# A change to a kernel

A Trainium2 kernel in raw Bass. Each change is traced through the code before it is run; then its result is given, and at the end why.

## The inputs

From the reference program:

~~~python
kernel_name = 'mk_sandwich_d1_jaxref_r2_a8ec8b'
~~~

The reference program's inputs, by name, type and shape:

~~~text
L0_attn_x: float32 [8, 2048, 512]
L0_attn_Wq: float32 [512, 512]
L0_attn_bq: float32 [512]
L0_attn_Wk: float32 [512, 512]
L0_attn_bk: float32 [512]
L0_attn_Wv: float32 [512, 512]
L0_attn_bv: float32 [512]
L0_attn_Wo: float32 [512, 512]
L0_attn_bo: float32 [512]
L0_ffn_attn_mask: bool [2048, 2048]
L0_ffn_Wg: float32 [512, 16]
L0_ffn_Wq: float32 [16, 512, 64]
L0_ffn_bq: float32 [16, 64]
L0_ffn_Wkv: float32 [16, 512, 128]
L0_ffn_bkv: float32 [16, 128]
L0_ffn_Wo: float32 [16, 64, 512]
L0_ffn_bo: float32 [512]
L0_ffn_ln_g: float32 [512]
L0_ffn_ln_b: float32 [512]
~~~

## The kernel

This version passes the check below. Parts that the changes do not touch are left out, as marked.

~~~python
from contextlib import ExitStack
import concourse.bass as bass
from concourse import mybir
F32 = mybir.dt.float32
F32R = mybir.dt.float32r
ALU = mybir.AluOpType
ACT = mybir.ActivationFunctionType
AX = mybir.AxisListType
P = 128
B, S, E = 8, 2048, 512
H = 16
D = E // H
EC = E // P
NT = B * S // P
NV = NT // 2
EPS = 1e-5
SCALE = 1.0 / float(D) ** 0.5
OFF = -float(2 ** 100)
DMA = 16
def fused(nc, xa, xt, xr, wq, wk, wv, wo, wq0, wk0, wv0, bq, bk, bv, bo, ln_g, ln_b, v_d, x_d, out):
    with ExitStack() as ctx:
        def sb(name, shape, dt=F32):
            return ctx.enter_context(nc.sbuf_tensor(name, shape, dt))
        def sem(name):
            return ctx.enter_context(nc.semaphore(name))
        def bank(name):
            return ctx.enter_context(nc.psum_tensor(name, [P, E], F32))
# ... lines 28 to 35 left out
        g_row = sb("g_row", [P, E])
        b_row = sb("b_row", [P, E])
# ... lines 38 to 40 left out
        x_t = [sb(f"x_t{i}", [P, 2, EC, P]) for i in range(2)]
# ... lines 42 to 49 left out
        p_bd = sb("p_bd", [P, 2, 2, E])
# ... lines 51 to 53 left out
        pT = [sb(f"pT{i}", [P, 16, 32]) for i in range(2)]
# ... lines 55 to 60 left out
        x1 = sb("x1", [P, 3, 2, E])
        z = sb("z", [P, 2, E])
        o_sb = sb("o_sb", [P, 2, 2, E])
        st = {k: sb(f"st{k}", [P, 2, 6]) for k in "XABC"}
        mv = {k: sb(f"mv{k}", [P, 2, 2]) for k in "ABC"}
        ve = {k: sb(f"ve{k}", [P, 2]) for k in "XABC"}
        rs = {k: sb(f"rs{k}", [P, 2, 2]) for k in "ABC"}
        nm = {k: sb(f"nm{k}", [P, 2]) for k in "ABC"}
        sh = {k: sb(f"sh{k}", [P, 2, 2]) for k in "ABC"}
        last_st = {k: sb(f"last_st{k}", [P, 2, 6]) for k in "ABC"}
        last_mv = {k: sb(f"last_mv{k}", [P, 2, 2]) for k in "ABC"}
        last_ve = {k: sb(f"last_ve{k}", [P, 2]) for k in "ABC"}
        last_rs = {k: sb(f"last_rs{k}", [P, 2]) for k in "ABC"}
        last_nm = {k: sb(f"last_nm{k}", [P, 1]) for k in "AC"}
        last_sh = {k: sb(f"last_sh{k}", [P, 1]) for k in "AC"}
        ps_v, ps_k, ps_q, ps_y = bank("ps_v"), bank("ps_k"), bank("ps_q"), bank("ps_y")
        ps_s = ctx.enter_context(nc.psum_tensor("ps_s", [P, 2, E], F32))
        ps_o = ctx.enter_context(nc.psum_tensor("ps_o", [P, 2, E], F32))
# ... lines 79 to 83 left out
        w_split = sem("w_split")
# ... lines 85 to 93 left out
        stats_done = {k: sem(f"stats_done{k}") for k in "XABC"}
        aggr_done = {k: sem(f"aggr_done{k}") for k in "XABC"}
        var_done = {k: sem(f"var_done{k}") for k in "XABC"}
        root_done = {k: sem(f"root_done{k}") for k in "XABC"}
        minus_done = {k: sem(f"minus_done{k}") for k in "ABC"}
        shift_done = {k: sem(f"shift_done{k}") for k in "ABC"}
# ... lines 100 to 115 left out
        o_ready = sem("o_ready")
# ... lines 117 to 123 left out
        p_moved = [sem(f"p_moved{i}") for i in range(2)]
# ... lines 125 to 130 left out
        pT_done = sem("pT_done")
# ... lines 132 to 135 left out
        lnx_done = sem("lnx_done")
        zg_done = sem("zg_done")
        z_done = sem("z_done")
        lnz_done = sem("lnz_done")
        out_done = sem("out_done")
        stored = [sem(f"stored{i}") for i in range(2)]
        last_stats = {k: sem(f"last_stats{k}") for k in "ABC"}
        last_aggr = {k: sem(f"last_aggr{k}") for k in "ABC"}
        last_var = {k: sem(f"last_var{k}") for k in "ABC"}
        last_root = {k: sem(f"last_root{k}") for k in "ABC"}
        last_minus = {k: sem(f"last_minus{k}") for k in "AC"}
        last_shift = {k: sem(f"last_shift{k}") for k in "AC"}
        lean_done = sem("lean_done")
        last_out = [sem(f"last_out{i}") for i in range(2)]
        raw = {"k": x1[:, 0:2, :, :].rearrange("p a b e -> p (a b) e"), "q": res[:, :, :, :].rearrange("p a b e -> p (a b) e"),
               "v": o_sb[:, :, :, :].rearrange("p a b e -> p (a b) e")}
        raw["o"] = raw["k"]
        w_0 = {"k": z[:, 0, :], "q": z[:, 1, :], "v": v_key[0][:, :, :].rearrange("p r d -> p (r d)")}
        w_b = {"k": x1[0:1, 2, 0, :], "q": x1[0:1, 2, 1, :], "v": v_key[1][0:1, :, :].rearrange("p r d -> p (r d)")}
        order = "kqvo"
        last_z, last_o = x_in[0], x_in[1]
        halves = (slice(0, 2), slice(2, 4))
        k_bank, q_bank, v_bank = {1: ps_o[:, 0, :]}, {1: ps_o[:, 1, :]}, {1: ps_y[:, :]}
        def tile(t):
            return 0 <= t < NT
        def pair(v):
            return 0 <= v < NV
        block = ctx.enter_context(nc.Block())
        @block.sync
        def _(sp):
# ... lines 166 to 169 left out
            def load_r(v):
                sp.dma_start(res[:, v % 2, :, :], xr[v]).then_inc(r_loaded[v % 2], DMA)
# ... lines 172 to 176 left out
            def rows_of(v):
                sp.wait_ge(root_done["X"], v + 1)
                if v >= 4:
                    sp.wait_ge(mr_loaded[v % 2], DMA * (v // 2 - 1))
                sp.dma_start(x_d[v % 2], mr[v % 3][:, 0:2, :].rearrange("p k j -> p (k j)")).then_inc(mr_stored[v % 2], DMA)
                sp.wait_ge(mr_stored[v % 2], DMA * (v // 2))
                if v >= 3:
                    sp.wait_ge(dev_put, 2 * (v - 1))
                sp.dma_start(mr_row[v % 2][:, :, :, :].rearrange("p n k j -> p (n k j)"),
                             x_d[v % 2].rearrange("(a p) q -> a (p q)", a=1).broadcast_to([P, 4 * P])
                             ).then_inc(mr_loaded[v % 2], DMA)
            def keys_out(t):
                sp.wait_ge(kT_done, t + 1)
                if t >= 2:
                    sp.wait_ge(s_ready, t - 1)
                else:
                    sp.wait_ge(k_zeroed, 1)
                for g in range(4):
                    rows = slice(32 * g, 32 * g + 32)
                    sp.dma_start(k_bd[rows, t % 2, g % 2, :], kT[t % 2][rows, :, :].rearrange("p n h -> p (n h)")
                                 ).then_inc(k_moved[t % 2], DMA)
            def values_back(t):
                sp.wait_ge(v_stored[t % 2], DMA * (t // 2 + 1))
                if t >= 2:
                    sp.wait_ge(o_ready, t - 1)
                sp.dma_start(v_key[t % 2][:, :, :],
                             v_d[t % 2].rearrange("(r w) (h d) -> (w h) r d", w=8, d=D)).then_inc(v_moved[t % 2], DMA)
            def next_x(v):
                sp.wait_ge(stats_done["X"], 2 * (v - 1))
                load_x(v)
            def next_xt(v):
                if v == 2:
                    sp.wait_ge(first_low, 1)
                sp.wait_ge(xlo_done, 2 * v - 3)
                load_xt(v)
            def store(v):
                sp.wait_ge(out_done, 2 * (v + 1))
                sp.dma_start(out[v], o_sb[:, v % 2, :, :]).then_inc(stored[v % 2], DMA)
# ... lines 215 to 227 left out
            load_xt(1)
            sp.wait_ge(stats_done["X"], 2)
            load_x(2)
            sp.wait_ge(w_split, 2)
            load_half("o", wo, 0)
            load_half("o", wo, 1)
            keys_out(0)
            keys_out(1)
            values_back(0)
            next_xt(2)
            keys_out(2)
            rows_of(2)
            values_back(1)
            sp.dma_start(bo_row[:, :], bo.rearrange("(a f) -> a f", a=1).broadcast_to([P, E])).then_inc(b_loaded, DMA)
            next_x(3)
            sp.dma_start(g_row[:, :], ln_g.rearrange("(a f) -> a f", a=1).broadcast_to([P, E])).then_inc(b_loaded, DMA)
            sp.dma_start(b_row[:, :], ln_b.rearrange("(a f) -> a f", a=1).broadcast_to([P, E])).then_inc(b_loaded, DMA)
            keys_out(3)
            values_back(2)
            sp.wait_ge(w_split, 4)
            load_r(0)
            load_r(1)
            next_x(4)
            next_xt(3)
            rows_of(3)
            for s in range(4, NT - 2):
                values_back(s - 1)
                if s % 2 == 0:
# ... lines 256 to 277 left out
            store(NV - 4)
            values_back(NT - 2)
            keys_out(NT - 1)
            sp.wait_ge(x1_done, 2 * (NV - 2))
            load_r(NV - 1)
            values_back(NT - 1)
            store(NV - 3)
            for j in range(2):
                sp.wait_ge(out_done, 2 * (NV - 2) + j + 1)
                sp.dma_start(out[NV - 2][:, j, :], o_sb[:, 0, j, :]).then_inc(stored[0], DMA)
            for j in range(2):
                sp.wait_ge(last_out[j], 1)
# ... lines 290 to 293 left out
        def _(pool):
            def root(k, v, scale=1.0, eps=EPS):
                pool.wait_ge(aggr_done[k], 2 * (v + 1))
                nc.gpsimd.tensor_scalar(ve[k][:, :], mv[k][:, :, 1], scale, eps, ALU.mult, ALU.add).then_inc(var_done[k], 1)
                pool.wait_ge(var_done[k], v + 1)
                nc.gpsimd.tensor_tensor(rs[k][:, v % 2, :], ve[k][:, :], minus_half[:, :], ALU.pow).then_inc(root_done[k], 1)
# ... lines 300 to 315 left out
            def x_low(t):
                pool.wait_ge(xhi_done, t + 1)
                nc.gpsimd.tensor_tensor(xT_lo[t % 2][:, :, :], x_t[t // 2 % 2][:, t % 2, :, :],
                                        xT_hi[t % 2][:, :, :].bitcast(F32), ALU.subtract).then_inc(xlo_done, 1)
            def low_o(i):
                pool.wait_ge(w_cast, 6 + i + 1)
                nc.gpsimd.tensor_tensor(wo_lo[:, halves[i], :], raw["o"][:, halves[i], :], wo_hi[:, halves[i], :].bitcast(F32),
                                        ALU.subtract).then_inc(w_split, 1)
            def x1_add(v, j):
                pool.wait_ge(lny_done, 2 * v + j + 1)
                nc.gpsimd.tensor_tensor(x1[:, v % 3, j, :], x1[:, v % 3, j, :], res[:, v % 2, j, :], ALU.add).then_inc(x1_done, 1)
            def z_add(v, j):
                pool.wait_ge(zg_done, 2 * v + j + 1)
                nc.gpsimd.tensor_tensor(z[:, j, :], z[:, j, :], b_row[:, :], ALU.add).then_inc(z_done, 1)
            def out_add(v, j):
                pool.wait_ge(lnz_done, 2 * v + j + 1)
                nc.gpsimd.tensor_tensor(o_sb[:, v % 2, j, :], o_sb[:, v % 2, j, :], x1[:, v % 3, j, :], ALU.add).then_inc(out_done, 1)
            def last_pow(k, j, scale=1.0, eps=EPS):
                pool.wait_ge(last_aggr[k], j + 1)
                nc.gpsimd.tensor_scalar(last_ve[k][:, j:j + 1], last_mv[k][:, j, 1:2], scale, eps, ALU.mult, ALU.add
                                        ).then_inc(last_var[k], 1)
                pool.wait_ge(last_var[k], j + 1)
                nc.gpsimd.tensor_tensor(last_rs[k][:, j:j + 1], last_ve[k][:, j:j + 1], minus_half[:, 0:1], ALU.pow
                                        ).then_inc(last_root[k], 1)
            def normalise(t):
                pool.wait_ge(inv_done, t + 1)
                nc.gpsimd.tensor_tensor(probs[t % 2][:, :, :, :].rearrange("p i u k -> p (i u) k"),
                                        probs[t % 2][:, :, :, :].rearrange("p i u k -> p (i u) k"),
                                        inv[t % 2][:, :, :].rearrange("p i u -> p (i u)").unsqueeze(2).to_broadcast([P, 32, H]),
                                        ALU.mult).then_inc(norm_done, 1)
            nc.gpsimd.memset(minus_half[:, :], -0.5).then_inc(consts, 1)
            for i, power in enumerate((0.5, -0.5, -1.0)):
                nc.gpsimd.memset(x_powers[:, i, :], power).then_inc(consts, 1)
# ... lines 349 to 410 left out
                        out_add(v, j)
            normalise(NT - 2)
            root("B", NV - 3, 1.0 + EPS, EPS * EPS)
            for j in range(2):
                z_add(NV - 3, j)
            normalise(NT - 1)
            root("C", NV - 3)
            for j in range(2):
                out_add(NV - 3, j)
            root("A", NV - 2)
            pool.wait_ge(r_loaded[0], DMA * (NV // 2))
            pool.wait_ge(r_loaded[1], DMA * (NV // 2))
            last_pow("A", 0)
            for j in range(2):
                x1_add(NV - 2, j)
            x1_add(NV - 1, 0)
            root("B", NV - 2, 1.0 + EPS, EPS * EPS)
            last_pow("B", 0, 1.0 + EPS, EPS * EPS)
            last_pow("A", 1)
            root("C", NV - 2)
            last_pow("B", 1, 1.0 + EPS, EPS * EPS)
            last_pow("C", 0)
            out_add(NV - 2, 0)
            last_pow("C", 1)
            out_add(NV - 2, 1)
            pool.wait_ge(lnz_done, 2 * NV - 1)
            nc.gpsimd.tensor_tensor(last_o[:, 0, :], last_o[:, 0, :], x1[:, (NV - 1) % 3, 0, :], ALU.add).then_inc(last_out[0], 1)
        @block.vector
        def _(dve):
            def moments(k, v):
                dve.wait_ge(stats_done[k], 2 * (v + 1))
                if v:
                    dve.wait_ge(minus_done[k], v)
                    dve.wait_ge(var_done[k], v)
                for j in range(2):
                    nc.vector.bn_aggr(mv[k][:, j, :], st[k][:, j, :]).then_inc(aggr_done[k], 1)
            def x_moments(v):
                if v:
                    dve.wait_ge(x_loaded[v % 2], DMA * ((v + 1) // 2))
                    dve.wait_ge(aggr_done["X"], 2 * v)
                for j in range(2):
                    if v == 0:
                        dve.wait_ge(x_first[j], DMA)
                    nc.vector.bn_stats(st["X"][:, j, :], x_in[v % 2][:, j, :]).then_inc(stats_done["X"], 1)
                dve.wait_ge(stats_done["X"], 2 * (v + 1))
                if v >= 3:
                    dve.wait_ge(vtok_done, 2 * (v - 2))
                if v >= 5:
                    dve.wait_ge(mr_stored[(v + 1) % 2], DMA * ((v - 3) // 2))
                for j in range(2):
                    nc.vector.bn_aggr(mr[v % 3][:, 0:2, j], st["X"][:, j, :]).then_inc(aggr_done["X"], 1)
# ... lines 462 to 476 left out
            def k_turn(t):
                dve.wait_ge(k_ready, t + 1)
                if t >= 2:
                    dve.wait_ge(k_moved[t % 2], 4 * DMA * (t // 2))
                nc.vector.transpose(kT[t % 2][:, :, :].rearrange("p n h -> p h n"),
                                    k_bank.get(t, ps_k[:, :]).rearrange("p (h d) -> p h d", d=D)).then_inc(kT_done, 1)
            def q_turn(t):
                dve.wait_ge(q_put, t + 1)
                if t >= 2:
                    dve.wait_ge(s_ready, t - 1)
                nc.vector.transpose(qT[t % 2][:, :, :].rearrange("p n h -> p h n"),
                                    q_sb[:, :].rearrange("p (h d) -> p h d", d=D)).then_inc(qT_done, 1)
            def y_in(t):
                v = t // 2
                dve.wait_ge(y_ready, t + 1)
                if t == 0:
                    dve.wait_ge(b_loaded, 3 * DMA)
                if v >= 3:
                    dve.wait_ge(out_done, 2 * (v - 3) + t % 2 + 1)
                nc.vector.tensor_tensor(x1[:, v % 3, t % 2, :], ps_y[:, :], bo_row[:, :], ALU.add).then_inc(y_done, 1)
            def y_stats(t):
                v = t // 2
                dve.wait_ge(y_done, t + 1)
                if v:
                    dve.wait_ge(aggr_done["A"], 2 * v)
                nc.vector.bn_stats(st["A"][:, t % 2, :], x1[:, v % 3, t % 2, :]).then_inc(stats_done["A"], 1)
                if t % 2 == 1:
                    moments("A", v)
            def less_top(t):
                scores = ps_s[:, :, 0:E // 2].rearrange("p r (i k) -> p r i k", k=H)
                tops = top[:, :, :].rearrange("p (r i) u -> p r (i u)", r=2)
                dve.wait_ge(s_ready, t + 1)
                nc.vector.tensor_reduce(tops, scores, AX.X, ALU.max).then_inc(top_done, 1)
                dve.wait_ge(top_done, t + 1)
                nc.vector.tensor_tensor(probs[t % 2][:, :, :, :].rearrange("p (r i) u k -> p r (i u) k", r=2), scores,
                                        tops.unsqueeze(3).to_broadcast([P, 2, 16, H]), ALU.subtract).then_inc(sub_done, 1)
            def weigh(t):
                dve.wait_ge(exp_done, t + 1)
                nc.vector.tensor_reduce(total[:, :, :].rearrange("p i u -> p (i u)"),
                                        probs[t % 2][:, :, :, :].rearrange("p i u k -> p (i u) k"), AX.X, ALU.add
                                        ).then_inc(total_done, 1)
                dve.wait_ge(total_done, 2 * t + 1)
                nc.vector.reciprocal(total[:, :, :], total[:, :, :]).then_inc(total_done, 1)
                dve.wait_ge(total_done, 2 * t + 2)
                nc.vector.tensor_tensor(inv[t % 2][:, :, :], total[:, :, :], own[:, :].unsqueeze(1).to_broadcast([P, 16, 2]),
                                        ALU.mult).then_inc(inv_done, 1)
            def p_turn(t):
                dve.wait_ge(norm_done, t + 1)
                if t >= 2:
                    dve.wait_ge(p_moved[t % 2], 4 * DMA * (t // 2))
                nc.vector.transpose(pT[t % 2][:, :, :], probs[t % 2][:, :, :, :].rearrange("p i u k -> p i (u k)")
                                    ).then_inc(pT_done, 1)
            def o_low(t):
                dve.wait_ge(ohi_done, t + 1)
                nc.vector.tensor_tensor(oT_lo[t % 2][:, :, :].rearrange("p a (r n) -> p r a n", r=2),
                                        ps_o[:, :, 0:E // 2].rearrange("p r (a n) -> p r a n", a=EC),
                                        oT_hi[t % 2][:, :, :].rearrange("p a (r n) -> p r a n", r=2).bitcast(F32),
                                        ALU.subtract).then_inc(olo_done, 1)
            def x1_stats(v):
                for j in range(2):
                    dve.wait_ge(x1_done, 2 * v + j + 1)
                    if v:
                        dve.wait_ge(aggr_done["B"], 2 * v)
                    nc.vector.bn_stats(st["B"][:, j, :], x1[:, v % 3, j, :]).then_inc(stats_done["B"], 1)
                moments("B", v)
            def z_stats(v):
                for j in range(2):
                    dve.wait_ge(z_done, 2 * v + j + 1)
                    if v:
                        dve.wait_ge(aggr_done["C"], 2 * v)
                    nc.vector.bn_stats(st["C"][:, j, :], z[:, j, :]).then_inc(stats_done["C"], 1)
                moments("C", v)
            def z_scale(v):
                for j in range(2):
                    dve.wait_ge(lnx_done, 2 * v + j + 1)
                    nc.vector.tensor_tensor(z[:, j, :], z[:, j, :], g_row[:, :], ALU.mult).then_inc(zg_done, 1)
            def last_moments(k, j, src):
                nc.vector.bn_stats(last_st[k][:, j, :], src).then_inc(last_stats[k], 1)
                dve.wait_ge(last_stats[k], j + 1)
                nc.vector.bn_aggr(last_mv[k][:, j, :], last_st[k][:, j, :]).then_inc(last_aggr[k], 1)
            def last_scale(j):
                dve.wait_ge(last_aggr["B"], j + 1)
                nc.vector.scalar_tensor_tensor(last_z[:, j, :], x1[:, (NV - 1) % 3, j, :], last_mv["B"][:, j, 0:1], g_row[:, :],
                                               ALU.subtract, ALU.mult).then_inc(zg_done, 1)
            def last_bias(j):
                dve.wait_ge(zg_done, 2 * NV - 1 + j)
                dve.wait_ge(last_root["B"], j + 1)
                nc.vector.scalar_tensor_tensor(last_z[:, j, :], last_z[:, j, :], last_rs["B"][:, j:j + 1], b_row[:, :],
                                               ALU.mult, ALU.add).then_inc(z_done, 1)
            x_moments(0)
            dve.wait_ge(consts, 9)
            nc.vector.tensor_reduce(own[:, :], block_of[:, :, :].rearrange("p c u -> p u c"), AX.X, ALU.add).then_inc(own_done, 1)
            dve.wait_ge(own_done, 1)
            even_out("k", 0)
# ... lines 571 to 610 left out
            for s in range(4, NT - 1):
# ... lines 612 to 614 left out
                weigh(s - 1)
                k_turn(s)
                p_turn(s - 1)
                o_low(s - 2)
                v = (s - 5) // 2
                if s % 2 == 1 and pair(v):
                    x1_stats(v)
# ... lines 622 to 624 left out
                v = (s + 4) // 2
                if s % 2 == 0 and v < NV:
                    x_moments(v)
                q_turn(s)
                v = (s - 5) // 2
                if s % 2 == 1 and pair(v):
                    z_scale(v)
            less_top(NT - 2)
            x1_stats(NV - 3)
            weigh(NT - 2)
            k_turn(NT - 1)
            p_turn(NT - 2)
            o_low(NT - 3)
            z_scale(NV - 3)
            q_turn(NT - 1)
            y_in(NT - 4)
            y_stats(NT - 4)
            less_top(NT - 1)
            weigh(NT - 1)
            z_stats(NV - 3)
            p_turn(NT - 1)
            o_low(NT - 2)
            y_in(NT - 3)
            y_stats(NT - 3)
            y_in(NT - 2)
            dve.wait_ge(y_done, NT - 1)
            last_moments("A", 0, x1[:, (NV - 1) % 3, 0, :])
            o_low(NT - 1)
            x1_stats(NV - 2)
            for j in range(2):
                dve.wait_ge(aggr_done["B"], 2 * (NV - 2) + j + 1)
                nc.vector.scalar_tensor_tensor(z[:, j, :], x1[:, (NV - 2) % 3, j, :], mv["B"][:, j, 0:1], g_row[:, :],
                                               ALU.subtract, ALU.mult).then_inc(zg_done, 1)
            y_in(NT - 1)
            dve.wait_ge(y_done, NT)
            last_moments("A", 1, x1[:, (NV - 1) % 3, 1, :])
            for j in range(2):
                dve.wait_ge(zg_done, 2 * (NV - 2) + j + 1)
                dve.wait_ge(root_done["B"], NV - 1)
                nc.vector.scalar_tensor_tensor(z[:, j, :], z[:, j, :], rs["B"][:, (NV - 2) % 2, j:j + 1], b_row[:, :],
                                               ALU.mult, ALU.add).then_inc(z_done, 1)
            dve.wait_ge(x1_done, 2 * NV - 1)
            last_moments("B", 0, x1[:, (NV - 1) % 3, 0, :])
            last = x1[:, (NV - 1) % 3, 1, :]
            dve.wait_ge(last_aggr["A"], 2)
            nc.vector.tensor_scalar(last, last, last_mv["A"][:, 1, 0:1], None, ALU.subtract).then_inc(lean_done, 1)
            last_scale(0)
            dve.wait_ge(lean_done, 1)
            dve.wait_ge(last_root["A"], 2)
            dve.wait_ge(r_loaded[1], DMA * (NV // 2))
            nc.vector.scalar_tensor_tensor(last, last, last_rs["A"][:, 1:2], res[:, (NV - 1) % 2, 1, :], ALU.mult, ALU.add
                                           ).then_inc(x1_done, 1)
            z_stats(NV - 2)
            last_bias(0)
            dve.wait_ge(x1_done, 2 * NV)
            last_moments("B", 1, last)
            last_scale(1)
            dve.wait_ge(z_done, 2 * NV - 1)
            last_moments("C", 0, last_z[:, 0, :])
            last_bias(1)
            dve.wait_ge(z_done, 2 * NV)
            last_moments("C", 1, last_z[:, 1, :])
            dve.wait_ge(last_aggr["C"], 2)
            nc.vector.tensor_scalar(last_z[:, 1, :], last_z[:, 1, :], last_mv["C"][:, 1, 0:1], None, ALU.subtract).then_inc(lean_done, 1)
            dve.wait_ge(lean_done, 2)
            dve.wait_ge(last_root["C"], 2)
            nc.vector.scalar_tensor_tensor(last_o[:, 1, :], last_z[:, 1, :], last_rs["C"][:, 1:2], last, ALU.mult, ALU.add
                                           ).then_inc(last_out[1], 1)
        @block.scalar
        def _(act):
            def shift(k, v):
                act.wait_ge(aggr_done[k], 2 * (v + 1))
                nc.scalar.activation(nm[k][:, :], mv[k][:, :, 0], ACT.Copy, scale=-1.0).then_inc(minus_done[k], 1)
                act.wait_ge(minus_done[k], v + 1)
                act.wait_ge(root_done[k], v + 1)
                for j in range(2):
                    nc.scalar.activation(sh[k][:, v % 2, j:j + 1], nm[k][:, j:j + 1], ACT.Identity,
                                         scale=rs[k][:, v % 2, j:j + 1]).then_inc(shift_done[k], 1)
            def scaled(dst, src, k, v, j):
                act.wait_ge(shift_done[k], 2 * (v + 1))
                return nc.scalar.activation(dst, src, ACT.Identity, bias=sh[k][:, v % 2, j:j + 1], scale=rs[k][:, v % 2, j:j + 1])
# ... lines 706 to 731 left out
            def q_in(t):
                act.wait_ge(q_ready, t + 1)
                if t:
                    act.wait_ge(qT_done, t)
                nc.scalar.activation(q_sb[:, :], q_bank.get(t, ps_q[:, :]), ACT.Copy, scale=mr[t // 2 % 3][:, 3, t % 2:t % 2 + 1]
                                     ).then_inc(q_put, 1)
            def v_in(t):
                act.wait_ge(v_ready, t + 1)
                if t >= 2:
                    act.wait_ge(v_stored[t % 2], DMA * (t // 2))
                nc.scalar.activation(v_tok[t % 2][:, :], v_bank.get(t, ps_v[:, :]), ACT.Copy, scale=mr[t // 2 % 3][:, 2, t % 2:t % 2 + 1]
                                     ).then_inc(vtok_done, 1)
                act.wait_ge(vtok_done, t + 1)
                if t >= 2:
                    act.wait_ge(v_moved[t % 2], DMA * (t // 2))
                nc.scalar.dma_start(v_d[t % 2], v_tok[t % 2][:, :]).then_inc(v_stored[t % 2], DMA)
            def o_high(t):
                act.wait_ge(o_ready, t + 1)
                nc.scalar.activation(oT_hi[t % 2][:, :, :].rearrange("p a (r n) -> p r a n", r=2),
                                     ps_o[:, :, 0:E // 2].rearrange("p r (a n) -> p r a n", a=EC), ACT.Copy
                                     ).then_inc(ohi_done, 1)
            def exponent(t):
                act.wait_ge(sub_done, t + 1)
                nc.scalar.activation(probs[t % 2][:, :, :, :], probs[t % 2][:, :, :, :], ACT.Exp, scale=SCALE
                                     ).then_inc(exp_done, 1)
            def probs_out(t):
                act.wait_ge(pT_done, t + 1)
                if t >= 2:
                    act.wait_ge(o_ready, t - 1)
                else:
                    act.wait_ge(p_zeroed, 1)
                for c in range(4):
                    rows = slice(32 * c, 32 * c + 32)
                    nc.scalar.dma_start(p_bd[rows, t % 2, c % 2, :], pT[t % 2][rows, :, :].rearrange("p n h -> p (n h)")
                                        ).then_inc(p_moved[t % 2], DMA)
            def y_scaled(v):
                shift("A", v)
                for j in range(2):
                    scaled(x1[:, v % 3, j, :], x1[:, v % 3, j, :], "A", v, j).then_inc(lny_done, 1)
            def x1_scaled(v):
                shift("B", v)
                for j in range(2):
                    scaled(z[:, j, :], x1[:, v % 3, j, :], "B", v, j).then_inc(lnx_done, 1)
            def z_scaled(v):
                shift("C", v)
                if v >= 2:
                    act.wait_ge(stored[v % 2], DMA * (v // 2))
                for j in range(2):
                    scaled(o_sb[:, v % 2, j, :], z[:, j, :], "C", v, j).then_inc(lnz_done, 1)
            def last_turn(k, dst, src):
                act.wait_ge(last_aggr[k], 1)
                nc.scalar.activation(last_nm[k][:, :], last_mv[k][:, 0, 0:1], ACT.Copy, scale=-1.0).then_inc(last_minus[k], 1)
                act.wait_ge(last_minus[k], 1)
                act.wait_ge(last_root[k], 1)
                nc.scalar.activation(last_sh[k][:, :], last_nm[k][:, :], ACT.Identity, scale=last_rs[k][:, 0:1]).then_inc(last_shift[k], 1)
                act.wait_ge(last_shift[k], 1)
                return nc.scalar.activation(dst, src, ACT.Identity, bias=last_sh[k][:, :], scale=last_rs[k][:, 0:1])
            act.wait_ge(consts, 1)
# ... lines 790 to 825 left out
            for s in range(4, NT - 1):
# ... lines 827 to 829 left out
                v = (s - 4) // 2
                if s % 2 == 0:
                    y_scaled(v)
                probs_out(s - 1)
                q_in(s)
                v_in(s)
                v = (s - 5) // 2
                if s % 2 == 1 and pair(v):
# ... lines 838 to 840 left out
                    z_scaled(v)
            o_high(NT - 3)
            exponent(NT - 2)
            x1_scaled(NV - 3)
            probs_out(NT - 2)
            q_in(NT - 1)
            exponent(NT - 1)
            v_in(NT - 1)
            o_high(NT - 2)
            z_scaled(NV - 3)
            probs_out(NT - 1)
            y_scaled(NV - 2)
            o_high(NT - 1)
            last_turn("A", x1[:, (NV - 1) % 3, 0, :], x1[:, (NV - 1) % 3, 0, :]).then_inc(lny_done, 1)
            z_scaled(NV - 2)
            last_turn("C", last_o[:, 0, :], last_z[:, 0, :]).then_inc(lnz_done, 1)
        @block.tensor
        def _(pe):
# ... lines 859 to 869 left out
            def keys(t):
                if t == 0:
                    pe.wait_ge(xhi_done, 1)
                else:
                    pe.wait_ge(xlo_done, t)
                if t >= 2:
                    pe.wait_ge(kT_done, 1 if t == 2 else t)
                project(t, "k", k_bank.get(t, ps_k[:, :]), wk_hi, wk_lo, k_ready)
            def queries(t):
                if t >= 2:
                    pe.wait_ge(q_put, 1 if t == 2 else t)
                project(t, "q", q_bank.get(t, ps_q[:, :]), wq_hi, wq_lo, q_ready)
            def values(t):
                if t >= 2:
                    pe.wait_ge(vtok_done, 1 if t == 2 else t)
                if t == 1:
                    pe.wait_ge(rows_put, 1)
                project(t, "v", v_bank.get(t, ps_v[:, :]), wv_hi, wv_lo, v_ready)
            def scores(t):
                pe.wait_ge(qT_done, t + 1)
                pe.wait_ge(k_moved[t % 2], 4 * DMA * (t // 2 + 1))
                if t:
                    pe.wait_ge(sub_done, t)
                for a in range(4):
                    for c in range(4):
                        n = 8 * a + 2 * c
                        for r in range(2):
                            half = slice(64 * r, 64 * r + 64)
                            mm = nc.tensor.matmul(ps_s[32 * c:32 * c + 32, r, a * 64:a * 64 + 64],
                                                  qT[t % 2][half, n:n + 2, :].rearrange("p n h -> p (n h)"),
                                                  k_bd[half, t % 2, :, n * H:n * H + 32], start=True, stop=True,
                                                  tile_position=(64 * r, 32 * c), skip_group_check=True)
                mm.then_inc(s_ready, 1)
            def mixed(t):
                pe.wait_ge(v_moved[t % 2], DMA * (t // 2 + 1))
                pe.wait_ge(p_moved[t % 2], 4 * DMA * (t // 2 + 1))
                if t:
                    pe.wait_ge(olo_done, t)
                else:
                    pe.wait_ge(kT_done, 2)
                    pe.wait_ge(q_put, 2)
                for a in range(4):
                    for g in range(4):
                        n = 8 * (g // 2) + 2 * a + g % 2
                        for r in range(2):
                            half = slice(64 * r, 64 * r + 64)
                            mm = nc.tensor.matmul(ps_o[32 * g:32 * g + 32, r, a * 64:a * 64 + 64],
                                                  v_key[t % 2][half, 4 * g + a, :], p_bd[half, t % 2, :, 32 * n:32 * n + 32],
                                                  start=True, stop=True, tile_position=(64 * r, 32 * g), skip_group_check=True)
                mm.then_inc(o_ready, 1)
            def output(t):
                pe.wait_ge(olo_done, t + 1)
                if t:
                    pe.wait_ge(y_done, t)
                else:
                    pe.wait_ge(w_split, 8)
                    pe.wait_ge(vtok_done, 2)
                o_hi, o_lo = oT_hi[t % 2], oT_lo[t % 2]
                for i, (o, w) in enumerate(((o_hi, wo_hi), (o_lo, wo_hi), (o_hi, wo_lo))):
                    for a in range(EC):
                        mm = nc.tensor.matmul(ps_y[:, :], o[:, a, :], w[:, a, :], start=i == 0 and a == 0,
                                              stop=i == 2 and a == EC - 1)
                mm.then_inc(y_ready, 1)
# ... lines 933 to 973 left out
            keys(NT - 2)
            queries(NT - 2)
            values(NT - 2)
            scores(NT - 2)
            mixed(NT - 3)
            keys(NT - 1)
            queries(NT - 1)
            output(NT - 4)
            scores(NT - 1)
# ... lines 983 to 988 left out
def build(nc, xa, xt, xr, wq, wk, wv, wo, wq0, wk0, wv0, bq, bk, bv, bo, ln_g, ln_b, out):
    v_d = nc.dram_tensor("v_d", (2, P, E), F32, kind="Internal").ap()
    x_d = nc.dram_tensor("x_d", (2, P, 4), F32, kind="Internal").ap()
    fused(nc, xa, xt, xr, wq, wk, wv, wo, wq0, wk0, wv0, bq, bk, bv, bo, ln_g, ln_b, v_d, x_d, out)
def kernel(**inputs):
# ... lines 994 to 1011 left out
    args = [nc.dram_tensor(n, a.shape, mybir.dt.from_np(a.dtype), kind="ExternalInput").ap()
            for n, a in arrays.items()]
    out = nc.dram_tensor("out_0", (NV, P, 2, E), F32, kind="ExternalOutput").ap()
# ... lines 1015 to 1019 left out
~~~

## The check

Each version is built for the chip and then run in the instruction-level simulator with its race detector on. The run must end, and the outputs must be finite and agree with the reference within bounds. A version can fail by a data race, a semaphore race, a deadlock, NaN or inf, wrong values, a read of memory that it has not written, or a refusal by the build. The simulator fills memory that was never written with NaN and refuses most reads of bytes that still belong to an earlier tile.

## Change 1, to the kernel above

~~~diff
--- before.py
+++ after.py
@@ -71,8 +71,8 @@
         last_mv = {k: sb(f"last_mv{k}", [P, 2, 2]) for k in "ABC"}
         last_ve = {k: sb(f"last_ve{k}", [P, 2]) for k in "ABC"}
         last_rs = {k: sb(f"last_rs{k}", [P, 2]) for k in "ABC"}
-        last_nm = {k: sb(f"last_nm{k}", [P, 1]) for k in "AC"}
-        last_sh = {k: sb(f"last_sh{k}", [P, 1]) for k in "AC"}
+        last_nm = {k: sb(f"last_nm{k}", [P, 1]) for k in "ABC"}
+        last_sh = {k: sb(f"last_sh{k}", [P, 1]) for k in "ABC"}
         ps_v, ps_k, ps_q, ps_y = bank("ps_v"), bank("ps_k"), bank("ps_q"), bank("ps_y")
         ps_s = ctx.enter_context(nc.psum_tensor("ps_s", [P, 2, E], F32))
         ps_o = ctx.enter_context(nc.psum_tensor("ps_o", [P, 2, E], F32))
@@ -139,14 +139,16 @@
         lnz_done = sem("lnz_done")
         out_done = sem("out_done")
         stored = [sem(f"stored{i}") for i in range(2)]
-        last_stats = {k: sem(f"last_stats{k}") for k in "ABC"}
-        last_aggr = {k: sem(f"last_aggr{k}") for k in "ABC"}
-        last_var = {k: sem(f"last_var{k}") for k in "ABC"}
-        last_root = {k: sem(f"last_root{k}") for k in "ABC"}
-        last_minus = {k: sem(f"last_minus{k}") for k in "AC"}
-        last_shift = {k: sem(f"last_shift{k}") for k in "AC"}
+        last_stats = {k: [sem(f"last_stats{k}{i}") for i in range(2)] for k in "ABC"}
+        last_aggr = {k: [sem(f"last_aggr{k}{i}") for i in range(2)] for k in "ABC"}
+        last_var = {k: [sem(f"last_var{k}{i}") for i in range(2)] for k in "ABC"}
+        last_root = {k: [sem(f"last_root{k}{i}") for i in range(2)] for k in "ABC"}
+        last_minus = {k: sem(f"last_minus{k}") for k in "ABC"}
+        last_shift = {k: sem(f"last_shift{k}") for k in "ABC"}
         lean_done = sem("lean_done")
         last_out = [sem(f"last_out{i}") for i in range(2)]
+        last_zg = sem("last_zg")
+        last_z_done = [sem(f"last_z_done{i}") for i in range(2)]
         raw = {"k": x1[:, 0:2, :, :].rearrange("p a b e -> p (a b) e"), "q": res[:, :, :, :].rearrange("p a b e -> p (a b) e"),
                "v": o_sb[:, :, :, :].rearrange("p a b e -> p (a b) e")}
         raw["o"] = raw["k"]
@@ -154,6 +156,8 @@
         w_b = {"k": x1[0:1, 2, 0, :], "q": x1[0:1, 2, 1, :], "v": v_key[1][0:1, :, :].rearrange("p r d -> p (r d)")}
         order = "kqvo"
         last_z, last_o = x_in[0], x_in[1]
+        def z_of(v, j):
+            return x_t[0][:, j, :, :].rearrange("p e n -> p (e n)") if v == NV - 2 else z[:, j, :]
         halves = (slice(0, 2), slice(2, 4))
         k_bank, q_bank, v_bank = {1: ps_o[:, 0, :]}, {1: ps_o[:, 1, :]}, {1: ps_y[:, :]}
         def tile(t):
@@ -195,6 +199,13 @@
                     rows = slice(32 * g, 32 * g + 32)
                     sp.dma_start(k_bd[rows, t % 2, g % 2, :], kT[t % 2][rows, :, :].rearrange("p n h -> p (n h)")
                                  ).then_inc(k_moved[t % 2], DMA)
+            def probs_half_out(t):
+                sp.wait_ge(pT_done, t + 1)
+                sp.wait_ge(o_ready, t - 1)
+                for c in range(2, 4):
+                    rows = slice(32 * c, 32 * c + 32)
+                    sp.dma_start(p_bd[rows, t % 2, c % 2, :], pT[t % 2][rows, :, :].rearrange("p n h -> p (n h)")
+                                 ).then_inc(p_moved[t % 2], DMA)
             def values_back(t):
                 sp.wait_ge(v_stored[t % 2], DMA * (t // 2 + 1))
                 if t >= 2:
@@ -235,21 +246,21 @@
             keys_out(1)
             values_back(0)
             next_xt(2)
+            sp.wait_ge(w_split, 4)
+            load_r(0)
             keys_out(2)
             rows_of(2)
             values_back(1)
+            next_x(3)
             sp.dma_start(bo_row[:, :], bo.rearrange("(a f) -> a f", a=1).broadcast_to([P, E])).then_inc(b_loaded, DMA)
-            next_x(3)
+            keys_out(3)
+            values_back(2)
+            next_xt(3)
             sp.dma_start(g_row[:, :], ln_g.rearrange("(a f) -> a f", a=1).broadcast_to([P, E])).then_inc(b_loaded, DMA)
             sp.dma_start(b_row[:, :], ln_b.rearrange("(a f) -> a f", a=1).broadcast_to([P, E])).then_inc(b_loaded, DMA)
-            keys_out(3)
-            values_back(2)
-            sp.wait_ge(w_split, 4)
-            load_r(0)
+            rows_of(3)
             load_r(1)
             next_x(4)
-            next_xt(3)
-            rows_of(3)
             for s in range(4, NT - 2):
                 values_back(s - 1)
                 if s % 2 == 0:
@@ -278,9 +289,11 @@
             store(NV - 4)
             values_back(NT - 2)
             keys_out(NT - 1)
+            probs_half_out(NT - 2)
             sp.wait_ge(x1_done, 2 * (NV - 2))
             load_r(NV - 1)
             values_back(NT - 1)
+            probs_half_out(NT - 1)
             store(NV - 3)
             for j in range(2):
                 sp.wait_ge(out_done, 2 * (NV - 2) + j + 1)
@@ -324,6 +337,9 @@
             def x1_add(v, j):
                 pool.wait_ge(lny_done, 2 * v + j + 1)
                 nc.gpsimd.tensor_tensor(x1[:, v % 3, j, :], x1[:, v % 3, j, :], res[:, v % 2, j, :], ALU.add).then_inc(x1_done, 1)
+            def z_scale(v, j):
+                pool.wait_ge(lnx_done, 2 * v + j + 1)
+                nc.gpsimd.tensor_tensor(z[:, j, :], z[:, j, :], g_row[:, :], ALU.mult).then_inc(zg_done, 1)
             def z_add(v, j):
                 pool.wait_ge(zg_done, 2 * v + j + 1)
                 nc.gpsimd.tensor_tensor(z[:, j, :], z[:, j, :], b_row[:, :], ALU.add).then_inc(z_done, 1)
@@ -331,12 +347,12 @@
                 pool.wait_ge(lnz_done, 2 * v + j + 1)
                 nc.gpsimd.tensor_tensor(o_sb[:, v % 2, j, :], o_sb[:, v % 2, j, :], x1[:, v % 3, j, :], ALU.add).then_inc(out_done, 1)
             def last_pow(k, j, scale=1.0, eps=EPS):
-                pool.wait_ge(last_aggr[k], j + 1)
+                pool.wait_ge(last_aggr[k][j], 1)
                 nc.gpsimd.tensor_scalar(last_ve[k][:, j:j + 1], last_mv[k][:, j, 1:2], scale, eps, ALU.mult, ALU.add
-                                        ).then_inc(last_var[k], 1)
-                pool.wait_ge(last_var[k], j + 1)
+                                        ).then_inc(last_var[k][j], 1)
+                pool.wait_ge(last_var[k][j], 1)
                 nc.gpsimd.tensor_tensor(last_rs[k][:, j:j + 1], last_ve[k][:, j:j + 1], minus_half[:, 0:1], ALU.pow
-                                        ).then_inc(last_root[k], 1)
+                                        ).then_inc(last_root[k][j], 1)
             def normalise(t):
                 pool.wait_ge(inv_done, t + 1)
                 nc.gpsimd.tensor_tensor(probs[t % 2][:, :, :, :].rearrange("p i u k -> p (i u) k"),
@@ -411,27 +427,33 @@
                         out_add(v, j)
             normalise(NT - 2)
             root("B", NV - 3, 1.0 + EPS, EPS * EPS)
-            for j in range(2):
-                z_add(NV - 3, j)
+            z_scale(NV - 3, 0)
+            z_add(NV - 3, 0)
             normalise(NT - 1)
+            z_scale(NV - 3, 1)
+            z_add(NV - 3, 1)
+            root("A", NV - 2)
             root("C", NV - 3)
-            for j in range(2):
-                out_add(NV - 3, j)
-            root("A", NV - 2)
             pool.wait_ge(r_loaded[0], DMA * (NV // 2))
+            x1_add(NV - 2, 0)
+            last_pow("A", 0)
+            x1_add(NV - 2, 1)
             pool.wait_ge(r_loaded[1], DMA * (NV // 2))
-            last_pow("A", 0)
-            for j in range(2):
-                x1_add(NV - 2, j)
             x1_add(NV - 1, 0)
             root("B", NV - 2, 1.0 + EPS, EPS * EPS)
+            last_pow("A", 1)
+            out_add(NV - 3, 0)
             last_pow("B", 0, 1.0 + EPS, EPS * EPS)
-            last_pow("A", 1)
+            last_pow("B", 1, 1.0 + EPS, EPS * EPS)
+            out_add(NV - 3, 1)
+            pool.wait_ge(lnx_done, 2 * (NV - 2) + 1)
+            nc.gpsimd.tensor_tensor(last_z[:, 0, :], last_z[:, 0, :], g_row[:, :], ALU.mult).then_inc(last_zg, 1)
+            pool.wait_ge(last_zg, 1)
+            nc.gpsimd.tensor_tensor(last_z[:, 0, :], last_z[:, 0, :], b_row[:, :], ALU.add).then_inc(last_z_done[0], 1)
             root("C", NV - 2)
-            last_pow("B", 1, 1.0 + EPS, EPS * EPS)
+            last_pow("C", 1)
             last_pow("C", 0)
             out_add(NV - 2, 0)
-            last_pow("C", 1)
             out_add(NV - 2, 1)
             pool.wait_ge(lnz_done, 2 * NV - 1)
             nc.gpsimd.tensor_tensor(last_o[:, 0, :], last_o[:, 0, :], x1[:, (NV - 1) % 3, 0, :], ALU.add).then_inc(last_out[0], 1)
@@ -544,25 +566,21 @@
                     dve.wait_ge(z_done, 2 * v + j + 1)
                     if v:
                         dve.wait_ge(aggr_done["C"], 2 * v)
-                    nc.vector.bn_stats(st["C"][:, j, :], z[:, j, :]).then_inc(stats_done["C"], 1)
+                    nc.vector.bn_stats(st["C"][:, j, :], z_of(v, j)).then_inc(stats_done["C"], 1)
                 moments("C", v)
             def z_scale(v):
                 for j in range(2):
                     dve.wait_ge(lnx_done, 2 * v + j + 1)
                     nc.vector.tensor_tensor(z[:, j, :], z[:, j, :], g_row[:, :], ALU.mult).then_inc(zg_done, 1)
+            def z_bias(j):
+                dve.wait_ge(zg_done, 2 * (NV - 2) + j + 1)
+                dve.wait_ge(root_done["B"], NV - 1)
+                nc.vector.scalar_tensor_tensor(z_of(NV - 2, j), z_of(NV - 2, j), rs["B"][:, (NV - 2) % 2, j:j + 1], b_row[:, :],
+                                               ALU.mult, ALU.add).then_inc(z_done, 1)
             def last_moments(k, j, src):
-                nc.vector.bn_stats(last_st[k][:, j, :], src).then_inc(last_stats[k], 1)
-                dve.wait_ge(last_stats[k], j + 1)
-                nc.vector.bn_aggr(last_mv[k][:, j, :], last_st[k][:, j, :]).then_inc(last_aggr[k], 1)
-            def last_scale(j):
-                dve.wait_ge(last_aggr["B"], j + 1)
-                nc.vector.scalar_tensor_tensor(last_z[:, j, :], x1[:, (NV - 1) % 3, j, :], last_mv["B"][:, j, 0:1], g_row[:, :],
-                                               ALU.subtract, ALU.mult).then_inc(zg_done, 1)
-            def last_bias(j):
-                dve.wait_ge(zg_done, 2 * NV - 1 + j)
-                dve.wait_ge(last_root["B"], j + 1)
-                nc.vector.scalar_tensor_tensor(last_z[:, j, :], last_z[:, j, :], last_rs["B"][:, j:j + 1], b_row[:, :],
-                                               ALU.mult, ALU.add).then_inc(z_done, 1)
+                nc.vector.bn_stats(last_st[k][:, j, :], src).then_inc(last_stats[k][j], 1)
+                dve.wait_ge(last_stats[k][j], 1)
+                nc.vector.bn_aggr(last_mv[k][:, j, :], last_st[k][:, j, :]).then_inc(last_aggr[k][j], 1)
             x_moments(0)
             dve.wait_ge(consts, 9)
             nc.vector.tensor_reduce(own[:, :], block_of[:, :, :].rearrange("p c u -> p u c"), AX.X, ALU.add).then_inc(own_done, 1)
@@ -615,6 +633,8 @@
                 weigh(s - 1)
                 k_turn(s)
                 p_turn(s - 1)
+                if s == NT - 2:
+                    q_turn(s)
                 o_low(s - 2)
                 v = (s - 5) // 2
                 if s % 2 == 1 and pair(v):
@@ -625,27 +645,27 @@
                 v = (s + 4) // 2
                 if s % 2 == 0 and v < NV:
                     x_moments(v)
-                q_turn(s)
+                if s < NT - 2:
+                    q_turn(s)
                 v = (s - 5) // 2
                 if s % 2 == 1 and pair(v):
                     z_scale(v)
+            k_turn(NT - 1)
             less_top(NT - 2)
+            weigh(NT - 2)
             x1_stats(NV - 3)
-            weigh(NT - 2)
-            k_turn(NT - 1)
             p_turn(NT - 2)
+            q_turn(NT - 1)
             o_low(NT - 3)
-            z_scale(NV - 3)
-            q_turn(NT - 1)
             y_in(NT - 4)
+            less_top(NT - 1)
             y_stats(NT - 4)
-            less_top(NT - 1)
             weigh(NT - 1)
-            z_stats(NV - 3)
+            o_low(NT - 2)
             p_turn(NT - 1)
-            o_low(NT - 2)
             y_in(NT - 3)
             y_stats(NT - 3)
+            z_stats(NV - 3)
             y_in(NT - 2)
             dve.wait_ge(y_done, NT - 1)
             last_moments("A", 0, x1[:, (NV - 1) % 3, 0, :])
@@ -653,41 +673,41 @@
             x1_stats(NV - 2)
             for j in range(2):
                 dve.wait_ge(aggr_done["B"], 2 * (NV - 2) + j + 1)
-                nc.vector.scalar_tensor_tensor(z[:, j, :], x1[:, (NV - 2) % 3, j, :], mv["B"][:, j, 0:1], g_row[:, :],
+                nc.vector.scalar_tensor_tensor(z_of(NV - 2, j), x1[:, (NV - 2) % 3, j, :], mv["B"][:, j, 0:1], g_row[:, :],
                                                ALU.subtract, ALU.mult).then_inc(zg_done, 1)
+            last = x1[:, (NV - 1) % 3, 1, :]
             y_in(NT - 1)
             dve.wait_ge(y_done, NT)
-            last_moments("A", 1, x1[:, (NV - 1) % 3, 1, :])
-            for j in range(2):
-                dve.wait_ge(zg_done, 2 * (NV - 2) + j + 1)
-                dve.wait_ge(root_done["B"], NV - 1)
-                nc.vector.scalar_tensor_tensor(z[:, j, :], z[:, j, :], rs["B"][:, (NV - 2) % 2, j:j + 1], b_row[:, :],
-                                               ALU.mult, ALU.add).then_inc(z_done, 1)
+            last_moments("A", 1, last)
+            z_bias(0)
             dve.wait_ge(x1_done, 2 * NV - 1)
             last_moments("B", 0, x1[:, (NV - 1) % 3, 0, :])
-            last = x1[:, (NV - 1) % 3, 1, :]
-            dve.wait_ge(last_aggr["A"], 2)
+            dve.wait_ge(last_aggr["A"][1], 1)
             nc.vector.tensor_scalar(last, last, last_mv["A"][:, 1, 0:1], None, ALU.subtract).then_inc(lean_done, 1)
-            last_scale(0)
             dve.wait_ge(lean_done, 1)
-            dve.wait_ge(last_root["A"], 2)
+            dve.wait_ge(last_root["A"][1], 1)
             dve.wait_ge(r_loaded[1], DMA * (NV // 2))
             nc.vector.scalar_tensor_tensor(last, last, last_rs["A"][:, 1:2], res[:, (NV - 1) % 2, 1, :], ALU.mult, ALU.add
                                            ).then_inc(x1_done, 1)
-            z_stats(NV - 2)
-            last_bias(0)
             dve.wait_ge(x1_done, 2 * NV)
             last_moments("B", 1, last)
-            last_scale(1)
-            dve.wait_ge(z_done, 2 * NV - 1)
+            z_bias(1)
+            dve.wait_ge(last_aggr["B"][1], 1)
+            nc.vector.scalar_tensor_tensor(last_z[:, 1, :], last, last_mv["B"][:, 1, 0:1], g_row[:, :],
+                                           ALU.subtract, ALU.mult).then_inc(lean_done, 1)
+            dve.wait_ge(lean_done, 2)
+            dve.wait_ge(last_root["B"][1], 1)
+            nc.vector.scalar_tensor_tensor(last_z[:, 1, :], last_z[:, 1, :], last_rs["B"][:, 1:2], b_row[:, :],
+                                           ALU.mult, ALU.add).then_inc(last_z_done[1], 1)
+            z_stats(NV - 2)
+            dve.wait_ge(last_z_done[1], 1)
+            last_moments("C", 1, last_z[:, 1, :])
+            dve.wait_ge(last_z_done[0], 1)
             last_moments("C", 0, last_z[:, 0, :])
-            last_bias(1)
-            dve.wait_ge(z_done, 2 * NV)
-            last_moments("C", 1, last_z[:, 1, :])
-            dve.wait_ge(last_aggr["C"], 2)
+            dve.wait_ge(last_aggr["C"][1], 1)
             nc.vector.tensor_scalar(last_z[:, 1, :], last_z[:, 1, :], last_mv["C"][:, 1, 0:1], None, ALU.subtract).then_inc(lean_done, 1)
-            dve.wait_ge(lean_done, 2)
-            dve.wait_ge(last_root["C"], 2)
+            dve.wait_ge(lean_done, 3)
+            dve.wait_ge(last_root["C"][1], 1)
             nc.vector.scalar_tensor_tensor(last_o[:, 1, :], last_z[:, 1, :], last_rs["C"][:, 1:2], last, ALU.mult, ALU.add
                                            ).then_inc(last_out[1], 1)
         @block.scalar
@@ -764,6 +784,13 @@
                     rows = slice(32 * c, 32 * c + 32)
                     nc.scalar.dma_start(p_bd[rows, t % 2, c % 2, :], pT[t % 2][rows, :, :].rearrange("p n h -> p (n h)")
                                         ).then_inc(p_moved[t % 2], DMA)
+            def probs_half_out(t):
+                act.wait_ge(pT_done, t + 1)
+                act.wait_ge(o_ready, t - 1)
+                for c in range(2):
+                    rows = slice(32 * c, 32 * c + 32)
+                    nc.scalar.dma_start(p_bd[rows, t % 2, c % 2, :], pT[t % 2][rows, :, :].rearrange("p n h -> p (n h)")
+                                        ).then_inc(p_moved[t % 2], DMA)
             def y_scaled(v):
                 shift("A", v)
                 for j in range(2):
@@ -777,12 +804,12 @@
                 if v >= 2:
                     act.wait_ge(stored[v % 2], DMA * (v // 2))
                 for j in range(2):
-                    scaled(o_sb[:, v % 2, j, :], z[:, j, :], "C", v, j).then_inc(lnz_done, 1)
+                    scaled(o_sb[:, v % 2, j, :], z_of(v, j), "C", v, j).then_inc(lnz_done, 1)
             def last_turn(k, dst, src):
-                act.wait_ge(last_aggr[k], 1)
+                act.wait_ge(last_aggr[k][0], 1)
                 nc.scalar.activation(last_nm[k][:, :], last_mv[k][:, 0, 0:1], ACT.Copy, scale=-1.0).then_inc(last_minus[k], 1)
                 act.wait_ge(last_minus[k], 1)
-                act.wait_ge(last_root[k], 1)
+                act.wait_ge(last_root[k][0], 1)
                 nc.scalar.activation(last_sh[k][:, :], last_nm[k][:, :], ACT.Identity, scale=last_rs[k][:, 0:1]).then_inc(last_shift[k], 1)
                 act.wait_ge(last_shift[k], 1)
                 return nc.scalar.activation(dst, src, ACT.Identity, bias=last_sh[k][:, :], scale=last_rs[k][:, 0:1])
@@ -830,8 +857,11 @@
                 v = (s - 4) // 2
                 if s % 2 == 0:
                     y_scaled(v)
+                if s == NT - 2:
+                    q_in(s)
                 probs_out(s - 1)
-                q_in(s)
+                if s < NT - 2:
+                    q_in(s)
                 v_in(s)
                 v = (s - 5) // 2
                 if s % 2 == 1 and pair(v):
@@ -841,17 +871,18 @@
                     z_scaled(v)
             o_high(NT - 3)
             exponent(NT - 2)
+            q_in(NT - 1)
+            probs_half_out(NT - 2)
             x1_scaled(NV - 3)
-            probs_out(NT - 2)
-            q_in(NT - 1)
             exponent(NT - 1)
             v_in(NT - 1)
             o_high(NT - 2)
-            z_scaled(NV - 3)
-            probs_out(NT - 1)
+            probs_half_out(NT - 1)
             y_scaled(NV - 2)
             o_high(NT - 1)
             last_turn("A", x1[:, (NV - 1) % 3, 0, :], x1[:, (NV - 1) % 3, 0, :]).then_inc(lny_done, 1)
+            z_scaled(NV - 3)
+            last_turn("B", last_z[:, 0, :], x1[:, (NV - 1) % 3, 0, :]).then_inc(lnx_done, 1)
             z_scaled(NV - 2)
             last_turn("C", last_o[:, 0, :], last_z[:, 0, :]).then_inc(lnz_done, 1)
         @block.tensor
@@ -974,9 +1005,9 @@
             keys(NT - 2)
             queries(NT - 2)
             values(NT - 2)
+            keys(NT - 1)
             scores(NT - 2)
             mixed(NT - 3)
-            keys(NT - 1)
             queries(NT - 1)
             output(NT - 4)
             scores(NT - 1)
~~~

### Trace

1. Inventory, in diff order, with NT = 8·2048/128 = 128 and NV = 64.
 - Buffers: `last_nm` and `last_sh` gain "B".
 - Semaphores: `last_stats/aggr/var/root` become pairs; `last_minus/shift` gain "B"; `last_zg` and `last_z_done` are new.
 - `z_of` maps z of pair 62 into `x_t[0]`.
 - SP: `probs_half_out` sends rows 64..127. `load_r(0)`, `next_x(3)`, `next_xt(3)`, `rows_of(3)` and the bias rows move; two half sends join the tail.
 - Pool: gains `z_scale`; the tail is reordered; the `last_z[:,0]` scale and bias move here.
 - DVE: `z_bias` is new; `q_turn(126)` moves earlier; the tail is reordered.
 - ACT: sends rows 0..63; `q_in` moves; `z_scaled(61)` is late; `last_turn("B")` is new.
 - PE: `keys(127)` goes before `scores(126)`.

2. New tiles and semaphores. The added SBUF is two [P,1] tiles, and 17 semaphores are added. The Trainium skill gives 256 semaphores per core, of which some are reserved; the printed families fall short of it, though some declarations are hidden. `last_sh["B"]` is written by `last_turn` before its read, behind `last_shift[k]`.

3. Does `z_of(62, j)` overwrite live data? `x_t[0][:, j]` is 4·128 = 512 floats, contiguous, the shape of z. Its last load is pair 62, tiles 124 and 125, and pair 64 does not exist. The printed readers finish by `xlo_done` 125; `keys(125)` waits on that, and `k_turn(125)` on DVE waits on `k_ready` 126. The DVE subtract comes much later, so the bytes are free. Writers and readers agree on the name: the subtract, `z_bias`, `z_stats(62)` and `z_scaled(62)` all use `z_of`.

4. SP start. Can `sp.wait_ge(w_split, 4)` before `keys_out(2)` block? `values_back(0)` before it already needs `values(0)`, whose weights come after k and q in `order = "kqvo"`. The body of `low` is hidden, but nothing printed makes split 4 depend on `keys_out(2)`. `res` still waits for the same count before it is refilled, so raw q is protected as before.

5. Bias rows: `y_in(0)` waits `b_loaded` 3·16. The g and b rows now follow `keys_out(3)` (`kT_done` 4), `values_back(2)` (`o_ready` 1) and `next_xt(3)` (`xlo_done` 3). A cycle would need DVE to run `y_in(0)` before `k_turn(3)`. The DVE prologue is left out, so its position cannot be read. Of the moved SP calls `x_moments(3)` needs only `next_x(3)`, which moves ahead; `next_x(4)` follows `rows_of(3)`, which asks `root_done["X"]` 4 and not x pair 4. No printed line makes a cycle; this stays an open risk.

6. s = 126. DVE does `weigh(125)`, `k_turn(126)`, `p_turn(125)`, `q_turn(126)`. The last needs `q_put` 127, from ACT's `q_in(126)` behind `y_scaled(61)`, which needs `y_stats(123)`. Is that stage after `q_turn(126)`? Three hidden lines stand before `weigh` and three after `x1_stats`. The epilogue starts with `k_turn(127)`, then `less_top(126)`, so `less_top(s-1)` belongs at the loop's head, leaving room there for `y_in` and `y_stats`. The later three fit a guarded `z_stats`, whose next call is `z_stats(61)`. That is an inference about left-out lines; no printed line contradicts it.

7. PE and `k_turn(127)`. `keys(127)` waits `kT_done` 127, given by `k_turn(126)` in the loop. DVE's `k_turn(127)` then waits `k_ready` 128, issued before `scores(126)`, and `k_moved[1]` 64·63 from `keys_out(125)`. No circle. `ps_k` is overwritten only after the transpose finished.

8. `q_turn(127)` waits `q_put` 128; ACT reaches `q_in(127)` after `exponent(126)`, and `queries(127)` waits `q_put` 127. `scores(127)` then has `qT_done` 128 and `keys_out(127)`. `less_top(127)` ahead of `y_stats(124)` only delays statistics; that stage waits `y_done` 125 itself.

9. Split of the probability send. Tile 126: ACT sends c = 0, 1 and SP c = 2, 3, in all 4·16 = 64 increments on `p_moved[0]`. `mixed(126)` waits 64·64 = 4096, the total of 64 even tiles, so no partial set meets it. Both queues wait `pT_done` 127, and `p_turn(126)` had waited 64·63, so older increments have landed. `o_ready` 125 and 126 protect the two `p_bd` slots. Between them SP waits `x1_done` 124, which `x1_stats(61)` already needs, so that wait does not hold up `probs_half_out(127)`.

10. Pair 61. Pool `z_scale(61,0)` waits `lnx_done` 123 and raises `zg_done` to 123; the second trip raises it to 124. DVE's next increments, 125 and 126, come after `z_stats(61)`, which waits `z_done` 123 and 124, each behind its `zg_done`. The two incrementing engines are therefore ordered. `normalise(127)` between the halves needs `weigh(127)`, hence `exponent(127)` after `x1_scaled(61)`, which needs `root("B",61)`, already issued on Pool.

11. Tail wait counts.
 - `last_turn("A")` needs `last_root["A"][0]`; Pool does `last_pow("A",0)` after `x1_add(62,0)`, fed by `y_scaled(62)`.
 - `x1_add(63,0)` gives `x1_done` 127; DVE gives 128 after waiting 127.
 - `root("B",62)` follows and frees `z_bias`.
 - `last_pow("A",1)` is reached before `out_add(61,0)`, so DVE gets `last_root["A"][1]`.
 - `z_scaled(61)` has `root("C",61)`, issued earlier, and lets `out_add(61,·)` go on.
 - `last_turn("B")` makes `lnx_done` 124 + 1 = 125, the Pool's wait 2·62+1.
 - `lean_done` reads 1, 2, 3 with matching waits.

12. End of the tail. DVE's second-half bias waits `last_root["B"][1]`; Pool does that `last_pow` before its `lnx_done` wait. `z_stats(62)` asks `minus_done["C"]` 62, from ACT's `z_scaled(61)` before `last_turn("B")`. Then `root("C",62)`, `last_pow("C",1)` and `("C",0)` follow the DVE order of moments. `lnz_done` reaches 126 from `z_scaled(62)` and 127 from the last turn, as awaited.

13. Delayed readers. `z` still holds pair 61 when `z_scaled(61)` runs late, because pair 62 writes `x_t[0]`. `x1` slot 1 and `o_sb` slot 1 have no later writer. `last_z[:,0]` is scaled in place, gets its bias behind `last_zg` and is read by DVE behind `last_z_done[0]`; the Trainium skill warns that consecutive Pool instructions are no barrier across cores, and a semaphore wait stands there. Values agree: (x−mean)·rs, then g, then b, equals the former fused order up to rounding.

14. Weighing: no printed line yields a race, wrong bytes or a certain cycle. The open doubts are the hidden places of `y_in(0)` and `y_stats(123)`, which could only give a hang. The riskiest new access is z of pair 62 in `x_t[0]`, closed by `pe.wait_ge(xlo_done, t)` in `keys`. The forecast is a pass.

Verdict before the run: it passes the check (chance of passing: 77 in 100).

### Result

The version passed the check. It also gave the right result on a Trainium2 chip.

## Why change 1 passed

A near version failed with a data race:

~~~text
RaceCondition: Single-core race (core 0)
WRITE(z) without proper synchronization with prior op READ(z) which is Activation instruction #2354, but this WRITE is only synchronized with Activation instructions through #2347.
Prior Instruction I-15950 : ACT Activation wait:S[shift_doneC]>=124 out=[dt.float32@o_sb_set+1024:[[2048, 128], [1, 512]]] in=[dt.float32@z_set:[[1024, 128], [1, 512]], dt.float32@shC_set+2:[[4, 128], [1, 1]], dt.float32@rsC_set+2:[[4, 128], [1, 1]], 0] func=ActivationFunctionType.Identity  update:S[lnz_done]++1
[cut]
~~~

From that version to this one:

~~~diff
--- before.py
+++ after.py
@@ -157,4 +157,6 @@
         order = "kqvo"
         last_z, last_o = x_in[0], x_in[1]
+        def z_of(v, j):
+            return x_t[0][:, j, :, :].rearrange("p e n -> p (e n)") if v == NV - 2 else z[:, j, :]
         halves = (slice(0, 2), slice(2, 4))
         k_bank, q_bank, v_bank = {1: ps_o[:, 0, :]}, {1: ps_o[:, 1, :]}, {1: ps_y[:, :]}
@@ -565,5 +567,5 @@
                     if v:
                         dve.wait_ge(aggr_done["C"], 2 * v)
-                    nc.vector.bn_stats(st["C"][:, j, :], z[:, j, :]).then_inc(stats_done["C"], 1)
+                    nc.vector.bn_stats(st["C"][:, j, :], z_of(v, j)).then_inc(stats_done["C"], 1)
                 moments("C", v)
             def z_scale(v):
@@ -574,5 +576,5 @@
                 dve.wait_ge(zg_done, 2 * (NV - 2) + j + 1)
                 dve.wait_ge(root_done["B"], NV - 1)
-                nc.vector.scalar_tensor_tensor(z[:, j, :], z[:, j, :], rs["B"][:, (NV - 2) % 2, j:j + 1], b_row[:, :],
+                nc.vector.scalar_tensor_tensor(z_of(NV - 2, j), z_of(NV - 2, j), rs["B"][:, (NV - 2) % 2, j:j + 1], b_row[:, :],
                                                ALU.mult, ALU.add).then_inc(z_done, 1)
             def last_moments(k, j, src):
@@ -672,5 +674,5 @@
             for j in range(2):
                 dve.wait_ge(aggr_done["B"], 2 * (NV - 2) + j + 1)
-                nc.vector.scalar_tensor_tensor(z[:, j, :], x1[:, (NV - 2) % 3, j, :], mv["B"][:, j, 0:1], g_row[:, :],
+                nc.vector.scalar_tensor_tensor(z_of(NV - 2, j), x1[:, (NV - 2) % 3, j, :], mv["B"][:, j, 0:1], g_row[:, :],
                                                ALU.subtract, ALU.mult).then_inc(zg_done, 1)
             last = x1[:, (NV - 1) % 3, 1, :]
@@ -803,5 +805,5 @@
                     act.wait_ge(stored[v % 2], DMA * (v // 2))
                 for j in range(2):
-                    scaled(o_sb[:, v % 2, j, :], z[:, j, :], "C", v, j).then_inc(lnz_done, 1)
+                    scaled(o_sb[:, v % 2, j, :], z_of(v, j), "C", v, j).then_inc(lnz_done, 1)
             def last_turn(k, dst, src):
                 act.wait_ge(last_aggr[k][0], 1)
~~~

The change moves `z_scaled(NV - 3)` (pair 61) on ACT from before `y_scaled(NV - 2)` to after `o_high(NT - 1)` and `last_turn("A", ...)`. That call reads `z[:, j, :]`. DVE then forms pair 62's z; before its subtract it runs `o_low(NT - 1)`, whose `ohi_done` wait covers ACT only up to `o_high(127)`. In the kernel before the change the read stood before that point on ACT, a strict FIFO by a skill page, so the wait covered it. Now it does not.

`z_of` keeps the change right: pair 62 goes to `x_t[0]`, so the late read of `z` meets no write.

The near version lacked this. Its message names the read: `shift_doneC>=124` is 2·(61+1), `o_sb` offset 1024 is slot 1, and `z` offset 0 is j = 0. The write is likely DVE's subtract into `z[:, 0, :]`. Seven activations lie from #2347 to #2354: two `last_turn` preliminaries, its output, three in `shift("C", 61)`, then the read. By that count #2347 is likely `o_high(127)`, exactly what DVE had awaited.

The rule, from the message: an engine's write must be synchronised with another engine's prior read of the same bytes. The new home is free: pair 62 is its last load, and `xlo_done` guards the printed reader.

The trace in hindsight. The forecast was right. Step 13 decided it: "`z` still holds pair 61 when `z_scaled(61)` runs late, because pair 62 writes `x_t[0]`"; step 3 showed the new home free. Recounted: 12 + 2 + 1 + 2 = 17 added semaphores; `lnx_done` 124 + 1 = 125; `mixed(126)` waits 64·64 = 4096. Step 3's count of 125 fits `next_xt`, where `first_low` stands apart, though `x_low`'s first call is left out. Steps 4, 5 and 6 rested on left-out lines: the `w_split` increments, the place of `y_in(0)`, and the loop's hidden `y_in` and `y_stats`. The pass settles that none of these hangs in the simulator; the chip run gave the right result too.

To carry over. When a read moves later on its engine, find which wait of the buffer's next writer used to cover it, and check that it still does or that the next write goes to other bytes already free.
